# A change to a kernel

A Trainium2 kernel in raw Bass. Each change is traced through the code before it is run; then its result is given, and at the end why.

## The inputs

From the reference program:

~~~python
kernel_name = 'mk_gnn_preln_d2_gnn_r8_4a5d30'
~~~

The reference program's inputs, by name, type and shape:

~~~text
x: float32 [6250, 256]
src: int32 [106250]
dst: int32 [106250]
edge_attr_4: float32 [106250, 4]
edge_attr_8: float32 [106250, 8]
node_vec1: float32 [6250, 1]
L0_gnn_W_sc0: float32 [64, 64]
L0_gnn_W_sc1: float32 [64, 64]
L0_gnn_W_lin1_0: float32 [64, 64]
L0_gnn_W_lin1_1: float32 [64, 64]
L0_gnn_fc_w0: float32 [8, 64]
L0_gnn_fc_w1: float32 [64, 256]
L0_gnn_W_lin2_0: float32 [128, 64]
L0_gnn_W_lin2_1: float32 [128, 64]
L1_gnn_W0: float32 [256, 256]
L1_gnn_al0: float32 [4, 64]
L1_gnn_ar0: float32 [4, 64]
L1_gnn_b0: float32 [256]
L1_gnn_W1: float32 [256, 256]
L1_gnn_al1: float32 [4, 64]
L1_gnn_ar1: float32 [4, 64]
L1_gnn_b1: float32 [256]
~~~

## The kernel

This version passes the check below. Parts that the changes do not touch are left out, as marked.

~~~python
from contextlib import ExitStack
import concourse.bass as bass
from concourse import mybir
F32 = mybir.dt.float32
I32 = mybir.dt.int32
ACT = mybir.ActivationFunctionType
ALU = mybir.AluOpType
AX = mybir.AxisListType
P = 128
N = 6250
E = 106250
D = 256
MUL = 64
HEADS = 4
HF = D // HEADS
NBAS = 8
RN = 64
G = 8
GE = G * P
NG = -(-E // GE)
# ... lines 21 to 23 left out
NB = 4
TW = NW // NB
# ... lines 26 to 32 left out
VT = QV * VP
QT = VT // 4
REAL = NPB - 1
MIN_QUADS, MAX_QUADS = -(-NG // 4), -(-(NG + N // TW) // 4)
TR = G * HEADS
LANES = HEADS * (G + 1)
SCRATCH = 9476
ZW = D + 2 * HEADS
PLACES = NB * TW + G * TW + NW
# ... lines 42 to 51 left out
def allocate(nc, ctx, io):
# ... lines 53 to 55 left out
    def sb(name, shape, dt=F32):
        return ctx.enter_context(nc.sbuf_tensor(name, shape, dt))
# ... lines 58 to 63 left out
    m.z_rows = [dram(f"z_rows{l}", (NC, ZW)) for l in range(2)]
# ... lines 65 to 76 left out
    m.first = sb("first", [P, NG, NB + 1])
    m.pick_cols = sb("pick_cols", [P, 2 * NW])
    m.quarters = sb("quarters", [P, NB])
# ... lines 80 to 88 left out
    m.wz = [sb(f"wz{l}", [P, 2, ZW]) for l in range(2)]
# ... lines 90 to 109 left out
def load_rest(eng, m, last_quad):
    first = eng.value_load(m.tab[0:1, bass.ds(last_quad + (3 * VT + 1 + QT), 1)], min_val=0, max_val=REAL - 1)
    lead = eng.value_load(m.tab[0:1, bass.ds(last_quad + (3 * VT + 1 + 2 * QT), 1)], min_val=1, max_val=MAX_QUADS)
    return first, lead
# ... lines 114 to 126 left out
def front_stage(nc, m):
    io = m.io
    V = nc.vector
    with ExitStack() as ctx:
        def sem(name):
            return m.sems.enter_context(nc.semaphore("fr_" + name))
        def ps(name):
            return ctx.enter_context(nc.psum_tensor("fr_" + name, [P, 512], F32))
# ... lines 135 to 144 left out
        b.rows = [part(P, PAIRS) for _ in range(ROW_SLOTS)]
# ... lines 146 to 151 left out
        ends = part(1, 2 * NG, I32)
        first_i = part(1, NTILES, I32)
        last_i = part(1, NTILES, I32)
        first_f = part(1, NB * NG)
        spans = part(1, NB * NG)
# ... lines 157 to 182 left out
        ps_rows, ps_first = ps("rows"), ps("first")
# ... lines 184 to 188 left out
        (s_bn, s_mv, s_sd, s_rs, s_nm, s_rz, s_h, s_h_pool, s_pT, s_hT, s_pO, s_rows, s_skip) = [
            sem(n) for n in ("bn", "mv", "sd", "rs", "nm", "rz", "h", "h_pool", "pT", "hT", "pO", "rows", "skip")]
        (s_ends, s_edges, s_dstrows, s_lin1, s_nvec, s_w, s_zero, s_blank, s_ident, s_iota, s_lanes, s_heads, s_sel, s_dve, s_pairs,
         s_first, s_places, s_bc, s_tab, s_tabback, s_flags, s_attT, s_att_wT, s_att, s_att_out) = [
            sem(n) for n in ("ends", "edges", "dstrows", "lin1", "nvec", "weights", "zeroed", "blank", "ident", "iota", "lanes",
                             "heads", "sel", "dve", "pairs", "first", "places", "rows_broadcast", "table_stored", "table_loaded",
# ... lines 195 to 199 left out
        def _(sp):
# ... lines 201 to 207 left out
            def first_layer():
                sp.wait_ge(s_zero, 1)
                for c in range(2):
                    for half in range(2):
                        rows = slice(half * MUL, half * MUL + MUL)
                        at = half * MUL
                        scalar_part = c == 0 and half == 0
                        sp.dma_start(m.lin1[rows, c, at:at + MUL],
                                     io["W_lin1_0" if scalar_part else "W_lin1_1"]).then_inc(s_lin1, 16)
                        sp.dma_start(m.lin1[rows, c, 2 * MUL + at:2 * MUL + at + MUL],
# ... lines 218 to 272 left out
            def store(n):
                sp.wait_ge(s_rows, 2 * n + 2)
                r = n % ROW_SLOTS
                sp.dma_start(pairs_of(m.h_rows, n), b.rows[r]).then_inc(st_rows[r], 16)
# ... lines 277 to 282 left out
            sp.dma_start(ends, io["dst_ends"]).then_inc(s_ends, 16)
# ... lines 284 to 302 left out
        def _(pool):
# ... lines 304 to 312 left out
            def lanes():
                nc.gpsimd.iota(m.drop[:], [[-1, TW]], base=0, channel_multiplier=1, allow_small_or_imprecise_dtypes=True)
                nc.gpsimd.memset(m.perm[:], 0.0)
                nc.gpsimd.memset(m.lane_sel[:], 0.0)
                nc.gpsimd.memset(m.fac_mask[:], 0.0)
                nc.gpsimd.memset(m.headsel[:], 0.0).then_inc(s_lanes, 1)
                pool.wait_ge(s_lanes, 1)
                sel = m.headsel[:, :, :].rearrange("h c (a f) -> h (c a) f", a=2)
                nc.gpsimd.affine_select(out=sel, in_=sel, compare_op=ALU.not_equal, fill=1.0, base=0,
                                        pattern=[[-1, HEADS], [0, HF]], channel_multiplier=1)
                fwd, bwd = [m.perm[:, k * LANES:(k + 1) * LANES].rearrange("r (h e) -> r h e", h=HEADS) for k in range(2)]
                for entries, lane, tiles in ((fwd[:, :, 1:G + 1], 0, G), (fwd[:, :, 0], G, 0),
                                             (bwd[:, :, 0:G], 1, G), (bwd[:, :, G], G, 0)):
                    nc.gpsimd.affine_select(out=entries, in_=entries, compare_op=ALU.not_equal, fill=1.0, base=-lane,
                                            pattern=[[-(G + 1), HEADS]] + ([[-1, tiles]] if tiles else []),
                                            channel_multiplier=1)
                EACH = LANES // HEADS
                spread = m.lane_sel[:, 0:P].rearrange("r (a f) -> r a f", a=2)
                half = m.fac_mask[:, 0:2]
                nc.gpsimd.affine_select(out=spread, in_=spread, compare_op=ALU.not_equal, fill=1.0, base=0,
                                        pattern=[[-EACH, 2], [0, HF]], channel_multiplier=1)
                nc.gpsimd.affine_select(out=half, in_=half, compare_op=ALU.is_ge, fill=LOW, base=0,
                                        pattern=[[-2 * EACH, 2]], channel_multiplier=1).then_inc(s_lanes, 1)
                pool.wait_ge(s_lanes, 2)
                nc.gpsimd.affine_select(out=spread, in_=spread, compare_op=ALU.not_equal, fill=1.0, base=-2 * EACH,
                                        pattern=[[-EACH, 2], [0, HF]], channel_multiplier=1)
                nc.gpsimd.affine_select(out=half, in_=half, compare_op=ALU.is_ge, fill=LOW, base=2 * EACH - 1,
                                        pattern=[[2 * EACH, 2]], channel_multiplier=-1)
                nc.gpsimd.affine_select(out=m.lane_sel[:, P:], in_=m.lane_sel[:, P:], compare_op=ALU.not_equal,
                                        fill=1.0, base=0, pattern=[[-EACH, HEADS]], channel_multiplier=1).then_inc(s_lanes, 1)
# ... lines 343 to 377 left out
            for n in range(NPB + 0):
                if n < NPB:
                    hidden(n)
                if n == 1:
                    lanes()
# ... lines 383 to 389 left out
        def _(pe):
# ... lines 391 to 399 left out
            def first_places():
                pe.wait_ge(s_dve, FIRST_DONE)
                nc.tensor.matmul(ps_first[:, 0:NB * NG], ones_lhs, first_f, start=True, stop=True).then_inc(s_first, 1)
# ... lines 403 to 464 left out
        def _(dve):
# ... lines 466 to 489 left out
            def skip(n, t):
# ... lines 491 to 494 left out
                V.scalar_tensor_tensor(sk[:, t, 0:MUL], pO[n % 2][t][:, D:D + MUL], zc, sk[:, t, 0:MUL], ALU.mult, ALU.add)
                V.scalar_tensor_tensor(
                    sk[:, t, MUL:D].rearrange("p (v c) -> p v c", c=3),
                    pO[n % 2][t][:, D + MUL:2 * D].rearrange("p (c v) -> p v c", c=3), zc,
                    sk[:, t, MUL:D].rearrange("p (v c) -> p v c", c=3), ALU.mult, ALU.add).then_inc(s_skip, 1)
# ... lines 500 to 505 left out
            def step_counts():
                dve.wait_ge(s_ends, 48)
                done(V.tensor_copy(first_f, first_i[:, 0::2]))
                marks["first"] = count[0]
                done(V.tensor_tensor(spans, last_i[:, 1::2], first_i[:, 0::2], ALU.subtract))
                done(V.tensor_reduce(widest, spans.rearrange("o (g k) -> o g k", k=NB), AX.X, ALU.max))
                V.tensor_scalar(wide, widest, float(TW), None, ALU.is_ge)
                done(V.tensor_tensor(span, ends[:, NG:2 * NG], ends[:, 0:NG], ALU.subtract))
# ... lines 514 to 517 left out
                done(V.scalar_tensor_tensor(wins, wins, 1.0, span7, ALU.add, ALU.add))
                done(V.tensor_tensor_scan(incl, ones_row, wins, 0.0, ALU.mult, ALU.add))
                V.tensor_tensor(rows3[:, 0:NG], incl, wins, ALU.subtract)
                done(V.tensor_scalar(rows3[:, 2 * NG:3 * NG], wide, float(TW - NW), float(NW), ALU.mult, ALU.add))
                done(V.tensor_tensor(rows3[:, NG:2 * NG], rows3[:, 0:NG], rows3[:, 2 * NG:3 * NG], ALU.mult))
                done(V.tensor_tensor(rows3[:, NG:2 * NG], ends[:, 0:NG], rows3[:, NG:2 * NG], ALU.subtract))
                marks["rows"] = count[0]
                done(V.tensor_copy(total[:, 0:1], incl[:, NG - 1:NG]))
                done(V.tensor_scalar(total[:, 0:1], total[:, 0:1], 3.0, None, ALU.add))
                done(V.tensor_scalar(total[:, 1:2], total[:, 0:1], -4.0, None, ALU.add))
                V.tensor_scalar(m.nsteps[:, :], total, 2, None, ALU.arith_shift_right)
            def lane_places():
                dve.wait_ge(s_lanes, 2)
                done(V.tensor_reduce(m.lane_low[:], m.perm[:, 0:LANES:G + 1], AX.X, ALU.add))
                V.tensor_scalar(m.lane_low[:], m.lane_low[:], -LOW, LOW, ALU.mult, ALU.add)
            def node_places():
# ... lines 534 to 537 left out
                V.tensor_scalar(m.quarters[:], m.cols[:, 0:NB], quarter[:, 1:2], None, ALU.is_equal)
# ... lines 539 to 541 left out
            def table():
# ... lines 543 to 551 left out
                done(V.tensor_reduce(cnt, h, AX.X, ALU.add))
                done(V.tensor_scalar(group, cnt, -1.0, None, ALU.add))
# ... lines 554 to 558 left out
                done(V.tensor_reduce(both, h2, AX.X, ALU.add))
                done(V.tensor_tensor(at, vcol, width, ALU.mult))
                done(V.tensor_tensor(at, at, base, ALU.add))
# ... lines 562 to 589 left out
            def block_places():
                dve.wait_ge(s_tabback, 64)
                block_of, first, lead = [m.tab[:, 3 * VT + 1 + k * QT:3 * VT + 1 + (k + 1) * QT] for k in range(3)]
# ... lines 593 to 597 left out
                done(V.tensor_tensor_scan(done_by[:, 1:QT + 1], quad_ones, final, 0.0, ALU.add, ALU.min))
                V.tensor_copy(first, done_by[:, 1:QT + 1])
                V.scalar_tensor_tensor(lead, gcols[0:1, 0:QT], 1.0, done_by[:, 1:QT + 1], ALU.add, ALU.subtract)
                done(V.tensor_tensor(final, done_by[:, 1:QT + 1], done_by[:, 0:QT], ALU.subtract))
                done(V.scalar_tensor_tensor(final, done_by[:, 1:QT + 1], -float(NPB), final, ALU.add, ALU.mult))
                done(V.tensor_scalar(block_of, final, float(REAL), None, ALU.add))
# ... lines 604 to 633 left out
            assert (marks["first"], marks["rows"], marks["table"], marks["flags"]) == (
                FIRST_DONE, ROWS_DONE, TABLE_DONE, FLAGS_DONE), marks
        @block.scalar
        def _(act):
# ... lines 638 to 655 left out
            def rows(n, t):
# ... lines 657 to 661 left out
                nc.scalar.activation(tile(b.rows[r])[:, t, :], pO[n % 2][t][:, 0:D], ACT.Copy, scale=zs).then_inc(s_rows, 1)
            def edge_places():
                act.wait_ge(s_first, 1)
                nc.scalar.copy(m.first[:, :, 0:NB], ps_first[:, 0:NB * NG].rearrange("p (g j) -> p g j", j=NB))
                for j in range(NB):
                    at = slice(j * TW, (j + 1) * TW)
                    ins = nc.scalar.copy(m.first[at, :, NB], ps_first[at, j:NB * NG:NB])
# ... lines 669 to 674 left out
            def att_weights(l):
                act.wait_ge(s_att, l + 1)
                at = 2 * l * 2 * HEADS
                nc.scalar.copy(m.wz[l][:, :, D:ZW],
                               ps_rows[:, at:at + 4 * HEADS].rearrange("p (c j) -> p c j", c=2)).then_inc(s_att_out, 1)
            for n in range(NPB + 3):
# ... lines 681 to 685 left out
                if n >= 3:
                    rows(n - 3, 0)
                    rows(n - 3, 1)
# ... lines 689 to 704 left out
STAGED = G + NB + 1
# ... lines 706 to 709 left out
def stage_places(nc, act, m, v, g, staged, columns, staged_ready):
    first = load_columns(act, m, v)
    minus_base = m.minus_base[:, bass.ds(v, 1)]
    nc.scalar.activation(staged[:, 0:G], m.dst[:, bass.ds(g * G, G)], ACT.Identity, bias=minus_base)
    nc.scalar.activation(staged[:, G:STAGED], m.first[:, bass.ds(g, 1), :].rearrange("p o k -> p (o k)"), ACT.Relu,
                         bias=minus_base)
    nc.scalar.copy(columns, m.pick_cols[:, bass.ds(first, NW)]).then_inc(staged_ready, 1)
def places_of(rec):
    a, b = NB * TW, NB * TW + G * TW
# ... lines 719 to 721 left out
def one_hot(hot, k):
    at = ((k % 2) * NB + k // 2) * TW
    return hot[:, at:at + TW]
def conv_stage(nc, m):
    V = nc.vector
    UNIT = 4
    BLOCKS = 8
    with ExitStack() as ctx:
        def sem(name):
            return m.sems.enter_context(nc.semaphore("ce_" + name))
# ... lines 732 to 760 left out
        node.rows = part(2 * ZW, slots=1)[0]
# ... lines 762 to 765 left out
        ps_part = ctx.enter_context(nc.psum_tensor("ce_part", [P, BLOCKS * MUL], F32))
# ... lines 767 to 771 left out
        second.x, second.hT, second.rows = xg[0][:, 0:2 * D], xg[1][:, 0:2 * PB], xg[2][:, 0:2 * ZW]
# ... lines 773 to 779 left out
        x_in, y_in, s_pX, s_x1, s_bn, s_mv, s_sd, s_rs, s_nm, s_h, s_pT, s_hT, s_pZ, s_rows, st_x1, st_hT, st_rows, dve_go = [
            sem("node_" + n) for n in ("x_in", "y", "pX", "x1", "bn", "mv", "sd", "rs", "nm", "h", "pT", "hT", "pZ", "rows",
# ... lines 782 to 791 left out
        def _(sp):
# ... lines 793 to 812 left out
            def store_rows(n, k, b=node):
                sp.wait_ge(s_rows, k * 2 + 4)
                sp.dma_start(rows_of(m.z_rows[0], n), tile(b.rows, ZW)).then_inc(st_rows, 16)
# ... lines 816 to 838 left out
            first, lead = load_rest(sp, m, last_quad)
# ... lines 840 to 842 left out
            with sp.Fori(first, REAL, 2) as n:
# ... lines 844 to 852 left out
        def _(act):
# ... lines 854 to 878 left out
            def rows(k, t):
# ... lines 880 to 882 left out
                nc.scalar.copy(node.rows[:, t * ZW:(t + 1) * ZW], ps_node[:, 0:ZW]).then_inc(s_rows, 1)
            def last_rows(k, t, b):
# ... lines 885 to 887 left out
                nc.scalar.copy(b.rows[:, t * ZW:(t + 1) * ZW], b.tables[t][:, 0:ZW]).then_inc(s_rows, 1)
            def step(quad, r, ahead):
# ... lines 890 to 895 left out
                nc.scalar.copy(sums, ps_part[:, :]).then_inc(sums_ready, 1)
# ... lines 897 to 900 left out
                if r == 3:
                    rows(quad, 1)
                if ahead >= 4:
                    stage(v + 4, r)
                if r == 2:
                    rows(quad, 0)
# ... lines 907 to 910 left out
            first, lead = load_rest(act, m, last_quad)
            with act.Fori(first, REAL, 2) as n:
# ... lines 913 to 939 left out
        def _(pe):
# ... lines 941 to 944 left out
            def weights(v, u, q):
# ... lines 946 to 948 left out
                for a in range(2):
                    for half in range(2):
                        rows = slice(half * RN, half * RN + RN)
                        col = (2 * a + q) * P
                        ins = nc.tensor.matmul(ps_w[q][:, 2 * half + a, :, :].rearrange("p k f -> p (k f)"),
                                               hidT[u][rows, col:col + P], m.fc1[rows, :], start=True, stop=True)
                ins.then_inc(w_ready, 1)
            def tile_sums(v, u, q):
# ... lines 957 to 960 left out
                for c in range(4):
                    for j in range(NB):
                        blocks = msg[q][:, j * BLOCKS * MUL:(j + 1) * BLOCKS * MUL].rearrange("p (b f) -> p b f", b=BLOCKS)
                        out = ps_part[j * TW:(j + 1) * TW, :].rearrange("p (b f) -> p b f", b=BLOCKS)
                        at = ((q * NB + j) * 4 + c) * TW
# ... lines 966 to 999 left out
            def table(k, t):
# ... lines 1001 to 1003 left out
                for c in range(2):
                    ins = nc.tensor.matmul(ps_node[:, 0:ZW], node.hT[:, c * PB + t * P:c * PB + (t + 1) * P],
                                           m.wz[0][:, c, :], start=(c == 0), stop=(c == 1))
                ins.then_inc(s_pZ, 1)
            def last_table(k, t, b):
                pe.wait_ge(s_hT, k + 1)
                for c in range(2):
                    ins = nc.tensor.matmul(b.tables[t][:, 0:ZW], b.hT[:, c * PB + t * P:c * PB + (t + 1) * P],
# ... lines 1012 to 1040 left out
            first, lead = load_rest(pe, m, last_quad)
            with pe.Fori(first, REAL, 2) as n:
# ... lines 1043 to 1052 left out
        def _(dve):
# ... lines 1054 to 1067 left out
            def one_hots(v, r, stored):
# ... lines 1069 to 1072 left out
                tiles = staged[r][:, 0:G].rearrange("p (j t) -> p j t", j=NB)
                beyond = staged[r][:, G:G + NB].rearrange("p (j o) -> p j o", o=1)
                V.tensor_tensor(rel.rearrange("p (q j) -> p j q", j=NB), tiles, beyond.broadcast_to([P, NB, 2]), ALU.subtract
                                ).then_inc(rel_ready, 1)
                V.tensor_tensor(selT[u].rearrange("p (j n) -> p j n", j=NB),
                                m.drop[:, :].rearrange("p (o n) -> p o n", o=1).broadcast_to([P, NB, TW]),
                                beyond.broadcast_to([P, NB, TW]), ALU.is_equal)
# ... lines 1080 to 1084 left out
            def node_picks(v, r):
                V.tensor_scalar(pick[r % 2], columns[r], staged[r][:, G + NB:STAGED], None, ALU.is_equal).then_inc(pick_ready, 1)
# ... lines 1087 to 1093 left out
            def add_window(v):
# ... lines 1095 to 1098 left out
                V.tensor_tensor(cols, cols, ps_sum[:, :, :], ALU.add).then_inc(added, 1)
# ... lines 1100 to 1109 left out
            def state(n, k, loaded, b=node):
# ... lines 1111 to 1113 left out
                for t in range(2):
                    zc = m.nvec[:, bass.ds(n * 2 + t, 1)]
                    V.scalar_tensor_tensor(x[:, t, 0:MUL], b.ps[:, t * D:t * D + MUL], zc, x[:, t, 0:MUL],
                                           ALU.mult, ALU.add)
                    ins = V.scalar_tensor_tensor(
                        x[:, t, MUL:D].rearrange("p (v c) -> p v c", c=3),
                        b.ps[:, t * D + MUL:(t + 1) * D].rearrange("p (c v) -> p v c", c=3), zc,
                        x[:, t, MUL:D].rearrange("p (v c) -> p v c", c=3), ALU.mult, ALU.add)
# ... lines 1122 to 1159 left out
            dve.sem_inc(s_pT, 1)
            dve.sem_inc(msg_ready, UNIT)
            V.memset(ps_sum[:], 0.0).then_inc(added, 1)
            one_hots(0, 0, None)
            node_picks(0, 0)
            scaled_one_hots(0, 0)
            all_steps(dve, last_quad, step)
            add_window(last_quad * 4 + 3)
            first, lead = load_rest(dve, m, last_quad)
            with dve.Fori(first, REAL, 2) as n:
                k = n + lead
                take_sums(n, k, last_quad * 4 + 6)
                take_sums(n + 1, k + 1, last_quad * 4 + 6, second)
                clear_sums(n, k)
                clear_sums(n + 1, k + 1)
                state(n, k, k * 16 + 32)
                state(n + 1, k + 1, k * 16 + 32, second)
                scales(k)
                scales(k + 1, second)
def gat_stage(nc, m, layer):
    V = nc.vector
    with ExitStack() as ctx:
        def sem(name):
            return m.sems.enter_context(nc.semaphore(f"ge{layer}_" + name))
        def sb(name, shape, dt=F32):
            return ctx.enter_context(nc.sbuf_tensor(f"ge{layer}_" + name, shape, dt))
        def ps(name, shape):
            return ctx.enter_context(nc.psum_tensor(f"ge{layer}_" + name, shape, F32))
        free, free_scratch = [3 * NC], [0]
        def part(width, parts=P):
            a = m.nodes[0:parts, free[0]:free[0] + width]
            free[0] += width
            assert free[0] <= 5 * NC
            return a
        def scratch(width, parts=P):
            a = m.scratch[0:parts, free_scratch[0]:free_scratch[0] + width]
            free_scratch[0] += width
            assert free_scratch[0] <= SCRATCH
            return a
        zg = [part(G * ZW) for r in range(4)]
        rec = [scratch(PLACES) for r in range(4)]
        selT, hot, pick = [list(a) for a in zip(*[places_of(a) for a in rec])]
        hotT = scratch(2 * P)
        idx = [scratch(G).bitcast(I32) for r in range(4)]
        erw = [scratch(HEADS) for r in range(4)]
        er4 = scratch(NB * HEADS)
        sums = scratch(D + HEADS)
        seg = [scratch(P + 1, LANES) for u in range(2)]
        run = [scratch(2 * LANES, 1) for u in range(2)]
        state = scratch(2 * LANES, 1)
        ends = scratch(2 * P, LANES)
        start_at = scratch(1, LANES)
        top = scratch(P, LANES)
        raw = scratch(TR)
        score = [scratch(LANES) for u in range(2)]
        diff = [scratch(LANES) for u in range(2)]
        node = Mem()
        node.x, node.h, node.hT, node.skip = [part(2 * PB) for _ in range(4)]
        node.rows = part(2 * ZW)
        node.den = part(PB, HEADS)
        node.zero = part(1)
        fd = [sb(f"fd{u}", [LANES, 1]) for u in range(2)]
        fac = [sb(f"fac{u}", [LANES, 3]) for u in range(2)]
        ps_eT = ps("eT", [LANES, 512])
        ps_hotT = ps("hotT", [P, 512])
        ps_er = ps("er", [P, 512])
        ps_node = ps("node", [P, 512])
        ps_runs = ps("runs", [P, 512])
        ps_part = ps("part", [P, 512])
        ps_sum = [ps(f"sum{u}", [P, 512]) for u in range(2)]
        second = Mem()
        second.x, second.h, second.hT, second.skip = [zg[0][:, i * 2 * PB:(i + 1) * 2 * PB] for i in range(4)]
        second.rows = zg[1][:, 0:2 * ZW]
        second.den = zg[1][0:HEADS, 2 * ZW:2 * ZW + PB]
        node.ps, second.ps = ps_node, ps_er
        node.tables, second.tables = [ps_node, ps_hotT], [ps_er, ps_runs]
        FAC = 3 * NW
        eT = ps_eT[:, 0:P]
        lv = ps_runs[0:1, 0:2 * LANES]
# ... lines 1239 to 1244 stand in the diff
        ROWS = 2 if layer == 0 else 1
        er_in = [sem(f"er_in{r}") for r in range(4)]
        rec_in = [sem(f"places_in{r}") for r in range(4)]
        seg_in = [sem(f"seg_in{u}") for u in range(2)]
        got = [sem(f"gathered{r}") for r in range(4)]
        (sp_done, pe_go, idx_ready, pool_go, hotT_ps, hotT_ready, er4_ps, er4_ready,
         er_ready, raw_ready, score_ready, eT_ready, ends_ready, lv_ready, state_ready, ini_ready, init_ready, fwd_ready,
         max_ready, maxT_ready, diff_ready, ex_ready, rows_scaled, rows_act_ready, half_summed, part_summed, sums_ready, scaled,
         summed, added) = [
            sem(n) for n in ("sp_done", "pe_go", "idx_ready", "pool_go", "hotT_ps", "hotT_ready", "er4_ps", "er4_ready", "er_ready", "raw_ready", "score_ready",
                             "eT_ready", "ends_ready", "lv_ready", "state_ready", "ini_ready", "init_ready", "fwd_ready",
                             "max_ready", "maxT_ready", "diff_ready", "ex_ready", "rows_scaled", "rows_act_ready",
                             "half_summed", "part_summed", "sums_ready", "scaled", "summed", "added")]
        block = ctx.enter_context(nc.Block())
        def lanes(a):
            return a.rearrange("p (h e) -> p e h", h=HEADS)[:, 0:G, :]
        def numerators(r):
            return zg[r].rearrange("p (k w) -> p k w", w=ZW)[:, :, D:D + HEADS]
        def head_rows(r, k, h):
            at = k * ZW + h * HF
            return zg[r][:, at:at + HF]
        @block.sync
        def _(sp):
            last_quad = load_last_quad(sp, m)
            def load_er(v, r):
                base = load_base(sp, m, v)
                sp.dma_start(erw[r], m.z_rows[layer][bass.ds(base, NW), D + HEADS:ZW]).then_inc(er_in[r], 16)
            def load_places(v, r):
                sp.dma_start(rec[r], places_row(m, v)).then_inc(rec_in[r], 16)
            def load_seg(v, u):
                g = load_group(sp, m, v)
                sp.dma_start(seg[u], m.tile_flags[bass.ds(g * LANES, LANES), :]).then_inc(seg_in[u], 16)
                sp.dma_start(run[u], m.run_flags[bass.ds(g, 1), :]).then_inc(seg_in[u], 16)
            def load_x(n, k):
                sp.wait_ge(s_hT, k + 1)
                sp.dma_start(node.x, m.hT[layer][bass.ds(n, 1), :, :].rearrange("o p n -> (o p) n")).then_inc(x_in, 16)
            def load_skip(n, k):
                sp.wait_ge(s_rows, k + 1)
                sp.dma_start(tile(node.skip), rows_of(m.x1_rows, n)).then_inc(skip_in, 16)
            def load_second(n, k):
                sp.wait_ge(s_den, k)
                sp.dma_start(second.x, m.hT[layer][bass.ds(n, 1), :, :].rearrange("o p n -> (o p) n")).then_inc(x_in, 16)
                if layer == 1:
                    sp.dma_start(tile(second.skip), rows_of(m.x1_rows, n)).then_inc(skip_in, 16)
            def store_hT(n, k, b=node):
                sp.wait_ge(s_hT, k + 2)
                sp.dma_start(m.hT[1][bass.ds(n, 1), :, :].rearrange("o p n -> (o p) n"), b.hT).then_inc(st_hT, 16)
            def store_rows(n, k, b=node):
                sp.wait_ge(s_rows, k * ROWS + 2 * ROWS)
                if layer == 0:
                    sp.dma_start(rows_of(m.z_rows[1], n), tile(b.rows, ZW)).then_inc(st_rows, 16)
                else:
                    sp.dma_start(rows_of(m.io["out"], n), tile(b.rows)).then_inc(st_rows, 16)
            for r in range(3):
                load_places(r, r)
            for r in range(4):
                load_er(r, r)
            for u in range(2):
                load_seg(u, u)
            slot = Mem()
            def step(quad, r, ahead):
                v = quad * 4 + r
                if r == 0:
                    slot.n = load_block(sp, m, quad)
                    load_x(slot.n, quad)
                    if layer == 1:
                        load_skip(slot.n, quad)
                if ahead >= 3:
                    sp.wait_ge(summed, v + 1)
                    load_places(v + 3, (r + 3) % 4)
                if ahead >= 4:
                    sp.wait_ge(er4_ps, v + 1)
                    load_er(v + 4, r)
                if ahead >= 2:
                    sp.wait_ge(diff_ready, v + 1)
                    load_seg(v + 2, r % 2)
                if r == 2 and layer == 0:
                    store_hT(slot.n, quad)
                if r == 3:
                    store_rows(slot.n, quad)
            sp.sem_inc(s_hT, 1)
            sp.sem_inc(s_rows, ROWS)
            sp.sem_inc(st_hT, 16)
            sp.sem_inc(st_rows, 16)
            all_steps(sp, last_quad, step)
            first, lead = load_rest(sp, m, last_quad)
            for r in range(4):
                sp.wait_ge(er_in[r], last_quad * 16 + 16)
                sp.wait_ge(rec_in[r], last_quad * 16 + 16).then_inc(sp_done, 1)
            for u in range(2):
                sp.wait_ge(seg_in[u], last_quad * 64 + 64).then_inc(sp_done, 1)
            with sp.Fori(first, REAL, 2) as n:
                k = n + lead
                load_x(n, k)
                if layer == 1:
                    load_skip(n, k)
                load_second(n + 1, k + 1)
                for part_of in (store_hT, store_rows) if layer == 0 else (store_rows,):
                    part_of(n, k)
                    part_of(n + 1, k + 1, second)
                for st in (st_hT, st_rows) if layer == 0 else (st_rows,):
                    sp.wait_ge(st, k * 16 + 48).then_inc(sp_done, 1)
        @block.scalar
        def _(act):
            last_quad = load_last_quad(act, m)
            def copy_hotT(v):
                act.wait_ge(hotT_ps, v + 1)
                nc.scalar.copy(hotT, ps_hotT[:, 0:2 * P]).then_inc(hotT_ready, 1)
            def exponential(k, b=node):
                act.wait_ge(s_v, k + 1)
                nc.scalar.activation(b.h, b.x, ACT.Relu, scale=-1.0).then_inc(s_neg, 1)
                act.wait_ge(s_neg, k + 1)
                nc.scalar.activation(b.h, b.h, ACT.Exp, scale=-1.0).then_inc(s_ex, 1)
                act.wait_ge(s_ex, k + 1)
                nc.scalar.activation(b.ps[:, :], b.h, ACT.Copy, bias=-1.0).then_inc(s_em, 1)
            def rows(k, t):
                act.wait_ge(s_pZ, k * 2 + (t + 1))
                if t == 0:
                    act.wait_ge(st_rows, k * 16 + 16)
                nc.scalar.copy(node.rows[:, t * ZW:(t + 1) * ZW], ps_node[:, 0:ZW]).then_inc(s_rows, 1)
            def last_rows(k, t, b):
                act.wait_ge(s_pZ, k * 2 + (t + 1))
                if t == 0 and b is node:
                    act.wait_ge(st_rows, k * 16 + 16)
                nc.scalar.copy(b.rows[:, t * ZW:(t + 1) * ZW], b.tables[t][:, 0:ZW]).then_inc(s_rows, 1)
            for r in range(4):
                stage_sources(nc, act, m, r, idx[r], idx_ready)
            for v in range(2):
# ... lines 1373 to 1378 stand in the diff
            def step(quad, r, ahead):
                v = quad * 4 + r
                u = r % 2
                if ahead >= 2:
                    copy_hotT(v + 2)
                if ahead >= 4:
                    stage_sources(nc, act, m, v + 4, idx[r], idx_ready)
                act.wait_ge(ex_ready, v * 2 + 2)
                for k in range(1, G, 2):
                    for h in range(HEADS):
                        at = k * ZW + D + h
                        ins = nc.scalar.activation(head_rows(r, k, h), head_rows(r, k, h), ACT.Copy,
                                                   scale=zg[r][:, at:at + 1])
                ins.then_inc(rows_act_ready, 1)
                act.wait_ge(part_summed, v + 5)
                act.wait_ge(summed, v + 1)
                nc.scalar.copy(sums, ps_part[:, 0:D + HEADS]).then_inc(sums_ready, 1)
                if ahead >= 1:
                    exponentials(v + 1, (r + 1) % 4, 1 - u)
                if r == 1:
                    exponential(quad)
                if r >= 2 and layer == 0:
                    rows(quad, r - 2)
            all_steps(act, last_quad, step)
            first, lead = load_rest(act, m, last_quad)
            with act.Fori(first, REAL, 2) as n:
                k = n + lead
                exponential(k)
                exponential(k + 1, second)
                if layer == 0:
                    for t in range(2):
                        last_rows(k, t, node)
                    for t in range(2):
                        last_rows(k + 1, t, second)
        @block.gpsimd
        def _(pool):
            last_quad = load_last_quad(pool, m)
            def step(quad, r, ahead):
                v = quad * 4 + r
                pool.wait_ge(idx_ready, v + 1).then_inc(pool_go, 1)
                for q, released in ((0, half_summed), (1, part_summed)):
                    pool.wait_ge(released, v + 1).then_inc(pool_go, 1)
                    for k in range(q, G, 2):
                        nc.gpsimd.indirect_dma_start(
                            zg[r][:, k * ZW:(k + 1) * ZW], None, m.z_rows[layer],
                            bass.IndirectOffsetOnAxis(ap=idx[r][:, k:k + 1], axis=0)).then_inc(got[r], 16)
            pool.sem_inc(half_summed, 4)
            all_steps(pool, last_quad, step)
        @block.tensor
        def _(pe):
            last_quad = load_last_quad(pe, m)
            def transpose_hot(v, r):
                pe.wait_ge(er4_ready, v + 1).then_inc(pe_go, 1)
                for q in range(2):
                    ins = nc.tensor.transpose(ps_hotT[:, q * P:(q + 1) * P], hot[r][:, q * P:(q + 1) * P], m.ident[:])
                ins.then_inc(hotT_ps, 1)
            def block_er(v, r, loaded):
                pe.wait_ge(rec_in[r], loaded)
                pe.wait_ge(hotT_ready, v + 1)
                pe.wait_ge(er_in[r], loaded)
                nc.tensor.matmul(ps_er4, selT[r], erw[r], start=True, stop=True).then_inc(er4_ps, 1)
            def spread_er(v):
                pe.wait_ge(hotT_ready, v + 2)
                W = NB * HEADS
                for q in range(2):
                    ins = nc.tensor.matmul(ps_er[:, q * W:(q + 1) * W], hotT[:, q * P:(q + 1) * P], er4,
                                           start=(q == 0), stop=True, skip_group_check=True)
                ins.then_inc(er_ready, 1)
            def transpose_scores(v, u):
                pe.wait_ge(score_ready, v + 1).then_inc(pe_go, 1)
                nc.tensor.transpose(eT, score[u], m.ident[:]).then_inc(eT_ready, 1)
            def line_up(v):
                pe.wait_ge(ends_ready, v + 1).then_inc(pe_go, 1)
                for k in range(2):
                    at = slice(k * LANES, (k + 1) * LANES)
                    ins = nc.tensor.matmul(lv[:, at], ends[:, P - 1 + k:P + k], m.perm[:, at],
                                           start=(k == 0), stop=True, skip_group_check=True)
                ins.then_inc(lv_ready, 1)
            def hand_back(v):
# ... lines 1458 to 1462 left out
            def transpose_max(v):
                pe.wait_ge(max_ready, v + 1).then_inc(pe_go, 1)
                nc.tensor.transpose(ps_max, top, m.ident[0:LANES, 0:LANES]).then_inc(maxT_ready, 1)
# ... lines 1466 to 1472 left out
            def tile_sums(v, r, q):
                if q == 0:
                    pe.wait_ge(rows_scaled, v + 1)
# ... lines 1476 to 1478 left out
                for j in range(NB):
                    k = 2 * j + q
                    ins = nc.tensor.matmul(ps_part[j * TW:(j + 1) * TW, 0:D + HEADS], one_hot(hot[r], k),
                                           zg[r][:, k * ZW:k * ZW + D + HEADS], start=(q == 0), stop=(q == 1),
# ... lines 1483 to 1500 left out
            def table(k, t):
# ... lines 1502 to 1504 left out
                for c in range(2):
                    ins = nc.tensor.matmul(ps_node[:, 0:ZW], node.hT[:, c * PB + t * P:c * PB + (t + 1) * P],
                                           m.wz[1][:, c, :], start=(c == 0), stop=(c == 1))
                ins.then_inc(s_pZ, 1)
            def last_table(k, t, b):
                pe.wait_ge(s_hT, k + 2)
                for c in range(2):
                    ins = nc.tensor.matmul(b.tables[t][:, 0:ZW], b.hT[:, c * PB + t * P:c * PB + (t + 1) * P],
# ... lines 1513 to 1532 left out
            transpose_max(0)
            spread_er(1)
            block_er(2, 2, 16)
            transpose_hot(2, 2)
            transpose_scores(1, 1)
            def step(quad, r, ahead):
                v = quad * 4 + r
                u = r % 2
                if ahead >= 1:
                    line_up(v + 1)
                tile_sums(v, r, 0).then_inc(half_summed, 1)
                if ahead >= 1:
                    hand_back(v + 1)
                if ahead >= 2:
                    spread_er(v + 2)
                if ahead >= 3:
                    block_er(v + 3, (r + 3) % 4, quad * 16 + (16 if r == 0 else 32))
                tile_sums(v, r, 1).then_inc(part_summed, 1)
                if ahead >= 1:
                    transpose_max(v + 1)
                if r == 0:
                    spread(quad)
                if r >= 2 and layer == 0:
                    table(quad, r - 2)
                if r == 2 and layer == 1:
                    to_rows(quad)
                if ahead >= 3:
                    transpose_hot(v + 3, (r + 3) % 4)
                if ahead >= 2:
                    transpose_scores(v + 2, u)
                factors(v, u)
                window_sums(v, r)
            all_steps(pe, last_quad, step)
            first, lead = load_rest(pe, m, last_quad)
            with pe.Fori(first, REAL, 2) as n:
                k = n + lead
                spread(k)
                spread(k + 1, second)
                if layer == 0:
                    for t in range(2):
                        last_table(k, t, node)
                    for t in range(2):
                        last_table(k + 1, t, second)
                else:
                    to_rows(k)
                    to_rows(k + 1, second)
        @block.vector
        def _(dve):
            last_quad = load_last_quad(dve, m)
            cols = m.nodes[:, 0:2 * NC].rearrange("p (c n) -> p c n", c=2)
            den = m.nodes[0:HEADS, 2 * NC:3 * NC]
            def place_er(v):
                dve.wait_ge(er4_ps, v + 1)
                V.tensor_tensor(er4.rearrange("p (j h) -> p j h", j=NB),
                                m.quarters[:, :].rearrange("p (j o) -> p j o", o=1).broadcast_to([P, NB, HEADS]),
                                ps_er4.rearrange("p (o h) -> p o h", o=1).broadcast_to([P, NB, HEADS]),
                                ALU.mult).then_inc(er4_ready, 1)
            def scores(v, r, gathered):
                dve.wait_ge(er_ready, v + 1)
                dve.wait_ge(got[r], gathered)
                el = zg[r].rearrange("p (a q w) -> p q a w", q=2, w=ZW)[:, :, :, D:D + HEADS]
                er = ps_er[:, 0:TR].rearrange("p (q a h) -> p q a h", q=2, h=HEADS)
                both = raw.rearrange("p (a q h) -> p q a h", q=2, h=HEADS)
                V.tensor_tensor(both, el, er, ALU.add).then_inc(raw_ready, 1)
                dve.wait_ge(raw_ready, v + 1)
                by_tile = raw.rearrange("p (k h) -> p k h", k=G)
                V.scalar_tensor_tensor(lanes(score[r % 2]), by_tile, NEG_SLOPE, by_tile, ALU.mult, ALU.max
                                       ).then_inc(score_ready, 1)
            def within_tiles(v, u, loaded):
                dve.wait_ge(eT_ready, v + 1)
                dve.wait_ge(seg_in[u], loaded)
                V.tensor_tensor_scan(ends[:, 0:P], seg[u][:, 0:P], eT, start_at, ALU.add, ALU.max)
                V.tensor_tensor_scan(ends[:, 2 * P - 1:P - 1:-1], seg[u][:, P:0:-1], eT[:, ::-1], LOW, ALU.add, ALU.max
                                     ).then_inc(ends_ready, 1)
            def over_tiles(v, u):
                dve.wait_ge(lv_ready, v + 1)
                V.tensor_tensor_scan(state[:, 0:LANES], run[u][:, 0:LANES], lv[:, 0:LANES], LOW, ALU.add, ALU.max)
                V.tensor_tensor_scan(state[:, 2 * LANES - 1:LANES - 1:-1], run[u][:, 2 * LANES - 1:LANES - 1:-1],
                                     lv[:, 2 * LANES - 1:LANES - 1:-1], LOW, ALU.add, ALU.max).then_inc(state_ready, 1)
            def into_tiles(v, u):
# ... lines 1613 to 1623 stand in the diff
                                       ALU.add, ALU.subtract)
# ... lines 1625 to 1639 stand in the diff
                first = cols[:, :, bass.ds(base, 1)]
                V.tensor_tensor(first, first, ps_sum[u][:, FAC:FAC + 2].rearrange("p (c o) -> p c o", o=1), ALU.mult)
                V.tensor_tensor(den[:, bass.ds(base, 1)], den[:, bass.ds(base, 1)], ps_sum[u][0:HEADS, FAC + 2:FAC + 3],
                                ALU.mult).then_inc(scaled, 1)
            def add_window(v, u, base):
                dve.wait_ge(scaled, v + 2)
                window = cols[:, :, bass.ds(base, NW)]
                V.tensor_tensor(window, window, ps_sum[u][:, 0:2 * NW].rearrange("p (c n) -> p c n", c=2), ALU.add)
                dwin = den[:, bass.ds(base, NW)]
                V.tensor_tensor(dwin, dwin, ps_sum[u][0:HEADS, 2 * NW:3 * NW], ALU.add).then_inc(added, 1)
            def denominators(n, k, windows, b=node):
                if b is node:
                    dve.wait_ge(added, windows)
                    dve.wait_ge(s_pR, k + 1)
                V.tensor_scalar(b.den, den[:, bass.ds(n * PB, PB)], 1e-30, None, ALU.max).then_inc(s_max, 1)
                dve.wait_ge(s_max, k + 1)
                V.reciprocal(b.den, b.den).then_inc(s_den, 1)
            def node_state(n, k, loaded, b=node):
                x, t = chunks(b.x), chunks(b.ps[:, :])
                dve.wait_ge(x_in, loaded)
                dve.wait_ge(s_pR, k + 2)
                V.tensor_tensor(t, cols[:, :, bass.ds(n * PB, PB)], t, ALU.mult).then_inc(s_t, 1)
                dve.wait_ge(s_t, k + 1)
                for c in range(2):
                    ins = V.scalar_tensor_tensor(x[:, c, :], x[:, c, :], m.bias[layer][:, c:c + 1], t[:, c, :],
                                                 ALU.add, ALU.add)
                ins.then_inc(s_v, 1)
            def clear_sums(n):
                every = chunks(m.nodes[:, 0:3 * NC], 3)
                V.tensor_copy(every[:, :, bass.ds(n * PB, PB)],
                              node.zero.rearrange("p (c o) -> p c o", c=1).broadcast_to([P, 3, PB]))
            def elu(k, b=node):
                dve.wait_ge(s_em, k + 1)
                if layer == 0 and b is node:
                    dve.wait_ge(st_hT, k * 16 + 16)
                V.scalar_tensor_tensor(b.hT, b.x, 0.0, b.ps[:, :], ALU.max, ALU.add).then_inc(s_hT, 1)
            def output(k, loaded, b=node):
                dve.wait_ge(s_pT, k + 1)
                dve.wait_ge(skip_in, loaded)
                if b is node:
                    dve.wait_ge(st_rows, k * 16 + 16)
                V.tensor_tensor(b.rows[:, 0:2 * D], b.ps[:, :], b.skip, ALU.add).then_inc(s_rows, 1)
            V.memset(node.zero, 0.0)
            dve.sem_inc(s_pR, 1)
            V.memset(ps_sum[1][:], 0.0).then_inc(added, 1)
            V.memset(start_at, LOW)
            for u in range(2):
                V.memset(score[u], LOW)
                V.memset(diff[u], 0.0)
            dve.sem_inc(summed, 1)
            place_er(0)
            scores(0, 0, 16 * G)
            place_er(1)
            within_tiles(0, 0, 32)
            over_tiles(0, 0)
            into_tiles(0, 0)
            finish_tiles(0, 0)
            differences(0, 0)
            scores(1, 1, 16 * G)
            place_er(2)
            scale_even_rows(0, 0)
            within_tiles(1, 1, 32)
            slot = Mem()
            def step(quad, r, ahead):
                v = quad * 4 + r
                u = r % 2
                if r == 0:
                    slot.n = load_block(dve, m, quad)
                if r == 0:
                    slot.base = load_base(dve, m, v - 1)
                base = slot.base
                if ahead >= 1:
                    over_tiles(v + 1, 1 - u)
                scale_first(v - 1, 1 - u, base)
                add_window(v - 1, 1 - u, base)
                if r == 0:
                    denominators(slot.n, quad, quad * 4 + 2)
                if r == 2:
                    elu(quad)
# ... lines 1719 to 1740 left out
            last = last_quad * 4 + 3
            base = load_base(dve, m, last)
            scale_first(last, 1, base)
            add_window(last, 1, base)
            first, lead = load_rest(dve, m, last_quad)
            with dve.Fori(first, REAL, 2) as n:
# ... lines 1747 to 1770 left out
def kernel(**inputs):
# ... lines 1772 to 1775 left out
    def padded(rows, n, fill=0):
        out = np.full((n,) + rows.shape[1:], fill, rows.dtype)
        out[:rows.shape[0]] = rows
# ... lines 1779 to 1806 left out
~~~

## The check

Each version is built for the chip and then run in the instruction-level simulator with its race detector on. The run must end, and the outputs must be finite and agree with the reference within bounds. A version can fail by a data race, a semaphore race, a deadlock, NaN or inf, wrong values, a read of memory that it has not written, or a refusal by the build. The simulator fills memory that was never written with NaN and refuses most reads of bytes that still belong to an earlier tile.

## Change 1, to the kernel above

~~~diff
--- before.py
+++ after.py
@@ -1239,6 +1239,8 @@
         ini = ps_runs[0:LANES, 128:130]
         ps_max = ps_runs[:, 256:256 + LANES]
         ps_er4 = ps_hotT[:, 2 * P:2 * P + HEADS]
+        ps_ex = [ps_er[:, (2 + u) * TR:(3 + u) * TR] for u in range(2)]
+        ahead_max = ps_eT[:, P:2 * P]
         (x_in, skip_in, s_max, s_den, s_pR, s_t, s_v, s_neg, s_ex, s_em, s_hT, s_pT, s_pZ, s_rows, st_hT, st_rows) = [
             sem("node_" + n) for n in ("x_in", "skip_in", "max", "den", "pR", "t", "v", "neg", "ex", "em", "hT", "pT", "pZ",
                                        "rows", "st_hT", "st_rows")]
@@ -1373,6 +1375,7 @@
                 copy_hotT(v)
             def exponentials(v, r, u):
                 act.wait_ge(diff_ready, v + 1)
+                nc.scalar.activation(ps_ex[u].rearrange("p (k h) -> p k h", k=G), lanes(diff[u]), ACT.Exp)
                 nc.scalar.activation(numerators(r), lanes(diff[u]), ACT.Exp).then_inc(ex_ready, 1)
                 nc.scalar.activation(fac[u][:, :], m.fac_mask[:, :], ACT.Exp, bias=fd[u][:, 0:1]).then_inc(ex_ready, 1)
             exponentials(0, 0, 0)
@@ -1613,11 +1616,11 @@
                 dve.wait_ge(ini_ready, v + 1)
                 V.tensor_copy(ends[:, P - 1:P + 1], ini).then_inc(init_ready, 1)
                 dve.wait_ge(init_ready, v + 1)
-                V.tensor_tensor_scan(top, seg[u][:, 0:P], eT, ends[:, P - 1:P], ALU.add, ALU.max).then_inc(fwd_ready, 1)
+                V.tensor_tensor_scan(ahead_max, seg[u][:, 0:P], eT, ends[:, P - 1:P], ALU.add, ALU.max).then_inc(fwd_ready, 1)
                 V.tensor_tensor(start_at, ends[:, P - 1:P], m.lane_low[:], ALU.add)
             def finish_tiles(v, u):
                 dve.wait_ge(fwd_ready, v + 1)
-                V.tensor_tensor_scan(top[:, ::-1], seg[u][:, P:0:-1], top[:, ::-1], ends[:, P:P + 1], ALU.add, ALU.max
+                V.tensor_tensor_scan(top[:, ::-1], seg[u][:, P:0:-1], ahead_max[:, ::-1], ends[:, P:P + 1], ALU.add, ALU.max
                                      ).then_inc(max_ready, 1)
                 dve.wait_ge(max_ready, v + 1)
                 V.scalar_tensor_tensor(fd[u][:, :], ends[:, P - 1:P], seg[u][:, 0:1], top[:, 0:1],
@@ -1625,15 +1628,14 @@
             def differences(v, u):
                 dve.wait_ge(maxT_ready, v + 1)
                 V.tensor_tensor(lanes(diff[u]), lanes(score[u]), lanes(ps_max), ALU.subtract).then_inc(diff_ready, 1)
-            def scale_rows(r, first, last):
-                by_tile = zg[r].rearrange("p (k w) -> p k w", w=ZW)[:, first:last:2]
-                rows = by_tile[:, :, 0:D].rearrange("p k (h f) -> p k h f", h=HEADS)
-                by = by_tile[:, :, D:D + HEADS].rearrange("p k (h o) -> p k h o", o=1)
+            def scale_rows(r, u, first, last):
+                rows = zg[r].rearrange("p (k w) -> p k w", w=ZW)[:, first:last:2, 0:D].rearrange("p k (h f) -> p k h f", h=HEADS)
+                by = ps_ex[u].rearrange("p (k h o) -> p k h o", k=G, o=1)[:, first:last:2]
                 return V.tensor_tensor(rows, rows, by.broadcast_to([P, len(range(first, last, 2)), HEADS, HF]), ALU.mult)
             def scale_even_rows(v, r):
                 dve.wait_ge(ex_ready, v * 2 + 1)
-                scale_rows(r, 0, NB)
-                scale_rows(r, NB, G).then_inc(rows_scaled, 1)
+                scale_rows(r, r % 2, 0, NB)
+                scale_rows(r, r % 2, NB, G).then_inc(rows_scaled, 1)
             def scale_first(v, u, base):
                 dve.wait_ge(summed, v + 2)
                 dve.wait_ge(added, v + 2)
~~~

### Trace

1. Hunks in order.
   - Names: `ps_ex[u]` is `ps_er[:, (2+u)*TR:(3+u)*TR]`. With TR = 8*4 = 32 that is columns 64:96 and 96:128 of the `ps_er` bank. `ahead_max` is columns 128:256 of the `ps_eT` bank, 36 partitions.
   - `exponentials`: an added ScalarE Exp from `lanes(diff[u])` into `ps_ex[u]`, with no increment of its own.
   - `into_tiles`: the forward scan writes `ahead_max` instead of `top`.
   - `finish_tiles`: the backward scan reads `ahead_max` reversed and writes `top`.
   - `scale_rows`: takes `u`, and the multiplier comes from `ps_ex[u]` instead of the numerators in `zg[r]`. `scale_even_rows` passes `r % 2`.

2. Shapes and operands. `lanes(diff[u])` is [128, 8, 4], and `ps_ex[u]` viewed with k=8 is [128, 8, 4]. `by` sliced 0:4:2 gives 2 tiles, 4:8:2 gives 2, and broadcasting to [128, 2, 4, 64] matches `rows`. The VectorE multiply has one PSUM input and one SBUF input. Each scan also has one PSUM tensor (`eT`, or `ahead_max`) beside SBUF `seg`. The Trainium skill's PSUM page permits one PSUM tensor input to VectorE and 4-byte writes from ScalarE and VectorE. All are fp32, so these operands are legal.

3. Does the multiply read `ps_ex` before it is written? The added Exp precedes the numerators Exp, whose completion raises `ex_ready` to v*2+1. `dve.wait_ge(ex_ready, v * 2 + 1)` follows that. ScalarE is a strict FIFO, and the numerators instruction sits behind the new one, so values for v = 0 are in columns 64:96 before `scale_rows(0, 0, 0, NB)`. The parity agrees: `exponentials(v+1, (r+1)%4, 1-u)` uses v+1's parity, as does `r % 2`.

4. Is `ps_ex[u]` overwritten too early? The next writer of the same half is two steps later. That writer waits `diff_ready` for v+2. Before that, PE passes `tile_sums(v, r, 0)`, which waits `rows_scaled >= v+1`, raised by the second half of the multiply; later `transpose_max(v+1)` leads to differences(v+1). The bytes are safe.

5. Does `ahead_max` meet the PE writes into `ps_eT`? `into_tiles(v)` runs after `eT_ready`, so after transpose_scores(v). The next PE write is transpose_scores(v+1). In the prologue PE does `transpose_max(0)` first, which waits `max_ready >= 1`, raised by the scan that reads `ahead_max`; `transpose_scores(1, 1)` follows it. In a step, `transpose_max(v + 1)` comes before `transpose_scores(v + 2, u)`. Write and read of `ahead_max` both lie between two PE writes, and `fwd_ready` orders them on VectorE. `top` is fully written by the reversed scan before `transpose_max` reads it. This hunk closes.

6. Does PE's `spread_er` meet the new ScalarE write in the `ps_er` bank? It writes columns 0:32 of the same bank and the same 128 partitions.
   - In a step: `spread_er(v + 2)` precedes `transpose_max(v + 1)`, which leads to `maxT_ready`, differences(v+1), `diff_ready`, then exponentials(v+1). PE matmuls complete in order, so that one is ordered. The following spread_er(v+3) stands behind tile_sums(v+1, r, 0), which waits `rows_scaled >= v+2`; ordered as well.
   - In the prologue: the printed order is `transpose_max(0)`, then `spread_er(1)`. exponentials(0) waits `diff_ready >= 1`, which follows transpose_max(0) but not spread_er(1). spread_er(1) waits `hotT_ready >= 3`. ScalarE issues the two copies `copy_hotT(0)` and `copy_hotT(1)` ahead of exponentials(0); the remaining count must be an initial increment in the left-out lines, because `spread_er(1)` precedes `transpose_hot(2, 2)` on PE and so cannot need copy 2. No printed wait on either side orders the PE write against the ScalarE write.

7. Does VectorE's read of `ps_er` meet the ScalarE write? `scores` reads `ps_er[:, 0:TR]`. The printed VectorE prologue is `differences(0, 0)` then `scores(1, 1, 16 * G)`.
   - differences(0) raises `diff_ready` to 1. That releases ScalarE's first instruction in exponentials(0), the write to `ps_er[:, 64:96]`.
   - At the same point VectorE moves to scores(1), which waits `er_ready >= 2` (spread_er(1)) and `got[1] >= 128` (the gather). Neither concerns exponentials(0).
   - The reverse direction: exponentials(0) waits only for differences(0), which precedes scores(1).
   
   So a ScalarE write and a VectorE read of one bank, on all four quadrants, have no ordering. The disjoint columns do not help: the PSUM page states that colliding accesses of two engines count per bank and quadrant, ScalarE write against VectorE read included, and that the chip does not arbitrate.

8. Could timing separate them? The gather for r = 1 may delay scores(1). spread_er(1) may also finish before differences(0). These are accidents of schedule. If both waits are already met, the Exp and the add start almost together after differences(0). Before the change, ScalarE's main-loop Exps wrote only SBUF, so nothing on ScalarE touched this bank at that point.

9. Does the surrounding code keep bank order elsewhere? `transpose_hot` waits `er4_ready` although `ps_er4` lies in other columns of `ps_hotT`, and `block_er` waits `hotT_ready` for the copy out of that bank. `line_up(v+1)` waits `ends_ready`, raised after differences(v) has read `ps_max`. Bank sharing is therefore guarded by waits there, and the new sharing has none for the prologue pairs of steps 6 and 7.

10. Steady state: the lines placing scores(v+2) within the VectorE step are left out, so that repetition is not claimed. The printed prologue is enough.

11. Remaining places: the tail reuses `ps_er` as `second.ps`, after the loop's waits on PE and VectorE; no SBUF grows. No count changes, since no increment was added or lost, so a hang is not expected.

12. Weighing: bytes, counts and shapes are sound, and `ahead_max` closes through `transpose_max`. The fault is the placement of `ps_ex` in the bank of `ps_er`: exponentials(0) on ScalarE is unordered with scores(1) on VectorE, and with spread_er(1) on PE. The expected failure is a PSUM bank conflict, reported as a data race. The doubt that remains is whether the simulated timing makes them overlap, if only overlap is judged.

Verdict before the run: it fails with a data race (chance of passing: 27 in 100).

### Result

The version failed with a data race.

~~~text
PsumBankConflict: PSUM bank conflict (core 0): Activation WRITE(ge0_er) and the earlier PE WRITE(ge0_er) both use PSUM bank 2, partitions 0-31, and nothing orders them: the earlier instruction is PE instruction #5374 and engine Activation is only synchronized with PE instructions through #5372.
Prior Instruction I-6298 :  PE Matmult out=[dt.float32@ge0_er_set+16:[[512, 128], [1, 16]]] in=[dt.float32@scratch_set+2352:[[9476, 128], [1, 16]], dt.float32@scratch_set+2176:[[9476, 128], [1, 128]]] start_tensor_calc=False stop_tensor_calc=True tile_size=(128, 128) tile_position=(0, 0)  update:S[ge0_er_ready]++1
Current Instruction I-5516 : ACT Activation wait:S[ge0_diff_ready]>=1 out=[dt.float32@ge0_er_set+64:[[512, 128], [1, 32]]] in=[dt.float32@scratch_set+3591:[[9476, 128], [1, 8], [9, 4]], 0, 1, 0] func=ActivationFunctionType.Exp 
~~~

## Trying a fix

Step 6 found this: PE #5374 is the second matmul of `spread_er(1)`, raising `er_ready`; the Activation waiting `diff_ready` >= 1 writes `ge0_er` from column 64, ordered only through #5372. Moving `ps_ex` to `ps_runs` also cures step 7, adding no wait.

~~~diff
--- before.py
+++ after.py
@@ -1240,5 +1240,5 @@
         ps_max = ps_runs[:, 256:256 + LANES]
         ps_er4 = ps_hotT[:, 2 * P:2 * P + HEADS]
-        ps_ex = [ps_er[:, (2 + u) * TR:(3 + u) * TR] for u in range(2)]
+        ps_ex = [ps_runs[:, (10 + u) * TR:(11 + u) * TR] for u in range(2)]
         ahead_max = ps_eT[:, P:2 * P]
         (x_in, skip_in, s_max, s_den, s_pR, s_t, s_v, s_neg, s_ex, s_em, s_hT, s_pT, s_pZ, s_rows, st_hT, st_rows) = [
~~~

Columns 320:384 of `ps_runs` are free beside `lv`, `ini` and `ps_max`. `diff_ready` follows the read of `ps_max`. The next PE write, `line_up(1)`, waits for `within_tiles(1, 1)`, which follows `scale_even_rows(0, 0)` on VectorE. No count or bank total changes. The risk is the left-out part of the VectorE step, which likely repeats that order; if it puts `within_tiles` before `scale_even_rows`, a conflict with `line_up` would appear. Chance of passing: 85 in 100.

The patched version passed the check.

The run confirms that with `ps_ex` in `ps_runs` no unordered pair is reported and the outputs agree; the patched version was not run on a chip. It cures the fault with existing waits. It adds no order, keeps both halves of `ps_ex` and gives up no part of the change. Steady state rests on the forecast's guess at left-out VectorE lines, which the passing run supports. The printed lines show no other place to mend.

## Why change 1 failed

The rule, in the message and the Trainium skill's PSUM page, counts by bank and quadrant, not by column. Before the change `ps_er` took PE writes and VectorE reads here, tied by `er_ready`; ScalarE did not touch it at this point. The page says the chip does not arbitrate: an overlap raises `PSUM_COLLISION`, so a chip is exposed too (not run).

The trace in hindsight. Step 6 decided it: it named the unordered pair, `spread_er(1)` on PE and exponentials(0) on ScalarE, and the message fits that pair. Step 12 put the VectorE pair of step 7 first; the message reports the PE pair. Step 7's pair, `scores(1, 1, 16 * G)` against the same Exp, also has no ordering in the printed lines, but no run reported it; the patched version lacks it, since `ps_ex` has left `ps_er`. The doubt in steps 8 and 12 about timing is settled: the message objects that "nothing orders them". Step 6's initial increment of `hotT_ready` rested on left-out lines.

To carry over. When an engine is given a new PSUM output in spare columns of an existing bank, check its waits against every other engine's access to that bank and quadrant, in the prologue as well as the loop, because disjoint columns do not separate them.
